# A change to a kernel

A Trainium2 kernel in Tile for eight cores. Each change is traced through the code before it is run; then its result is given, and at the end why.

## The inputs

From the reference program:

~~~python
kernel_name = 'mk_prb_d1_jaxref_r8_b4c78d'
~~~

The reference program's inputs, by name, type and shape, before any split over the cores:

~~~text
L0_attn_x: bfloat16 [1, 1024, 512]
L0_attn_in_proj_w: bfloat16 [18560, 512]
L0_attn_conv_w: bfloat16 [10240, 1, 4]
L0_attn_conv_b: bfloat16 [10240]
L0_attn_dt_bias: bfloat16 [128]
L0_attn_A_log: bfloat16 [128]
L0_attn_D: bfloat16 [128]
L0_attn_norm_w: bfloat16 [8192]
L0_attn_out_proj_w: bfloat16 [512, 8192]
L0_ffn_base_W: bfloat16 [512, 512]
L0_ffn_router_W: bfloat16 [8, 512]
L0_ffn_lora_A: bfloat16 [8, 512, 16]
L0_ffn_lora_B: bfloat16 [8, 16, 512]
~~~

## The kernel

This version passes the check below.

~~~python
from concourse import mybir
import concourse.bass as bass
from concourse.kernels.custom_comms.mesh import tile_mesh_einops_device, tile_mesh_allgather_device
BF = mybir.dt.bfloat16
F32 = mybir.dt.float32
AF = mybir.ActivationFunctionType
OP = mybir.AluOpType
AX = mybir.AxisListType
GRP = [list(range(8))]
EPS = 1e-5
NB, TB = 4, 256
NZ = 8
NBIG = 11
NWARM = 13
def input_shard_spec():
    ax = ("core_a", "core_b", "hbm")
    return {
        "L0_attn_dt_bias": (ax,),
        "L0_attn_A_log": (ax,),
        "L0_attn_D": (ax,),
        "L0_attn_norm_w": (ax,),
        "L0_attn_out_proj_w": (None, ax),
        "L0_ffn_base_W": (ax, None),
        "L0_ffn_lora_B": (None, None, ax),
    }
def kernel(tc, ins, outs):
    nc = tc.nc
    out = outs[0]
    x = ins["L0_attn_x"]
    W = ins["L0_attn_in_proj_w"]
    pid = nc.sync.partition_id()
    pg = nc.gpsimd.partition_id()
    with (
        tc.sbuf_pool(name="cst", bufs=1) as cst,
        tc.sbuf_pool(name="wk", bufs=2) as wk,
        tc.psum_pool(name="pm", bufs=2) as pm,
        tc.psum_pool(name="pd", bufs=2) as pd,
        tc.tile_pool(name="dr", bufs=1, space=bass.MemoryType.DRAM) as dr,
    ):
        def mmps(dtype=F32, n=512):
            return pm.tile([128, n], dtype, tag="mm", name="mm")
        def big():
            return wk.tile([128, 2590], BF, tag="big", name="big", bufs=NBIG)
        x_sb = cst.tile([128, NZ, 512], BF, name="x_sb")
        for q in range(4):
            nc.scalar.dma_start(out=x_sb[:, 2 * q:2 * q + 2, :], in_=x[0, 256 * q:256 * q + 256, :].rearrange("(q p) d -> p q d", p=128))
        WT = cst.tile([128, 4, 2304], BF, name="WT")
        WX = cst.tile([128, 4, 224], BF, name="WX")
        for a, n in ((0, 256), (256, 256), (512, 512)):
            nc.sync.dma_start_transpose(out=WT[:, :, a:a + n], in_=W[bass.ds(pid * 1024 + (8192 + a), n), :])
        nc.sync.dma_start_transpose(out=WT[:, :, 1024:1152], in_=W[bass.ds(pid * 128 + 16384, 128), :])
        nc.sync.dma_start_transpose(out=WT[:, :, 1152:1280], in_=W[bass.ds(pid * 128 + 17408, 128), :])
        nc.sync.dma_start_transpose(out=WX[:, :, 192:208], in_=W[bass.ds(pid * 16 + 18432, 16), :])
        nc.sync.dma_start_transpose(out=WX[:, :, 128:192], in_=ins["L0_ffn_base_W"][:, :])
        NST = 10 + 8
        stage = cst.tile([NST, 128], BF, name="stage")
        cb = ins["L0_attn_conv_b"]
        cw = ins["L0_attn_conv_w"]
        cwst = big()[0:10, 0:512].rearrange("p (c k) -> p c k", k=4)
        rst = big()[0:8, 0:512]
        Dst = cst.tile([8, 2], BF, name="Dst")
        alog = cst.tile([128, 16], BF, name="alog")
        dtb = cst.tile([128, 16], BF, name="dtb")
        lB = cst.tile([128, 64], BF, name="lB")
        xcol = cst.tile([128, NZ, 64], BF, name="xcol")
        def params_a():
            nc.gpsimd.dma_start(out=stage[0:8, :], in_=cb[bass.ds(pg * 1024, 1024)].rearrange("(a c) -> a c", c=128))
            nc.gpsimd.dma_start(out=stage[8:10, :], in_=cb[8192:10240].rearrange("(a g c) -> a g c", a=2, c=128)[:, bass.ds(pg, 1), :].rearrange("a g c -> a (g c)"))
            nc.gpsimd.dma_start(out=cwst[0:8, :, :], in_=cw[bass.ds(pg * 1024, 1024), 0, :].rearrange("(a c) k -> a c k", c=128))
            nc.gpsimd.dma_start(out=cwst[8:10, :, :], in_=cw[8192:10240, 0, :].rearrange("(a g c) k -> a g c k", a=2, c=128)[:, bass.ds(pg, 1), :, :].rearrange("a g c k -> a (g c) k"))
            nc.gpsimd.dma_start(out=rst, in_=ins["L0_ffn_router_W"][:, :])
        def params_l(k):
            nc.gpsimd.dma_start(
                out=WX[:, k, 0:128].rearrange("p (e r) -> p e r", e=8),
                in_=ins["L0_ffn_lora_A"][:, 128 * k:128 * k + 128, :].rearrange("e p r -> p e r"),
            )
        def params_b():
            nc.gpsimd.dma_start(out=dtb[:], in_=ins["L0_attn_dt_bias"][None, :].to_broadcast([128, 16]))
            nc.gpsimd.dma_start(out=alog[:], in_=ins["L0_attn_A_log"][None, :].to_broadcast([128, 16]))
            nc.gpsimd.dma_start(out=stage[10:18, :], in_=ins["L0_attn_norm_w"][:].rearrange("(a c) -> a c", c=128))
            nc.gpsimd.dma_start(out=Dst[:], in_=ins["L0_attn_D"][:].rearrange("(a c) -> a c", c=2))
            nc.gpsimd.dma_start(out=lB[:], in_=ins["L0_ffn_lora_B"][:, :, :].rearrange("e r c -> (e r) c"))
            nc.gpsimd.dma_start(out=xcol[:], in_=x[0, :, bass.ds(pg * 64, 64)].rearrange("(z p) c -> p z c", p=128))
        xnT = cst.tile([128, 4, NZ * 128], BF, name="xnT")
        def ln_stats(q):
            mv = wk.tile([128, 2, 2], F32, name="mv")
            rs = wk.tile([128, 2], F32, name="rs")
            for j in range(2):
                st = wk.tile([128, 6], F32, name="st")
                nc.vector.bn_stats(out=st[:], in_=x_sb[:, 2 * q + j, :])
                nc.vector.bn_aggr(out=mv[:, j, :], in_=st[:])
            nc.vector.tensor_scalar(rs[:], mv[:, :, 1], EPS, None, op0=OP.add)
            nc.gpsimd.tensor_tensor(rs[:], rs[:], mhalf[:], op=OP.pow)
            return mv, rs
        def ln_norm(q, mv, rs):
            for j in range(2):
                t = 2 * q + j
                nc.vector.tensor_scalar(x_sb[:, t, :], x_sb[:, t, :], mv[:, j, 0:1], rs[:, j:j + 1], op0=OP.subtract, op1=OP.mult)
                pt_ = mmps(BF, 512)
                for k in range(4):
                    nc.tensor.transpose(out=pt_[:, 128 * k:128 * k + 128], in_=x_sb[:, t, 128 * k:128 * k + 128], identity=ident[:])
                nc.scalar.activation(xnT[:, :, 128 * t:128 * t + 128], pt_[:].rearrange("p (k t) -> p k t", k=4), AF.Copy)
        us = {}
        hsc = {}
        sg = {}
        xTs = {}
        BT = cst.tile([128, NB, 2, 128], BF, name="BT")
        GRPS = ((0, 4), (4, 4), (8, 2))
        def pair():
            return pd.tile([128, 4, TB], F32, tag="df", name="df")
        def u_start(b):
            u = big()[:].rearrange("p (c t) -> p c t", c=10)
            us[b] = u
            if b == 0:
                nc.vector.memset(u[:, :, 0:3], 0.0)
            else:
                nc.vector.tensor_copy(u[:, :, 0:3], us[b - 1][:, :, TB:TB + 3])
        def u_grp(b, gi):
            t0 = TB * b
            c0, n = GRPS[gi]
            ps = pair()
            for j in range(n):
                ct = c0 + j
                for k in range(4):
                    nc.tensor.matmul(ps[:, j, :], lhsT=WT[:, k, 128 * ct:128 * ct + 128], rhs=xnT[:, k, t0:t0 + TB], start=(k == 0), stop=(k == 3))
            if b < 2:
                nc.scalar.activation(us[b][:, c0:c0 + n, 3:3 + TB], ps[:, 0:n, :], AF.Copy)
            else:
                nc.vector.tensor_copy(us[b][:, c0:c0 + n, 3:3 + TB], ps[:, 0:n, :])
        def ph_u(b):
            if b:
                u_start(b)
            for gi in range(3):
                u_grp(b, gi)
        stks = {}
        def ph_stk(b):
            u = us[b]
            for i in range(4):
                st_ = big()
                sv = st_[:, 0:2560].rearrange("p (c t) -> p c t", c=10)
                stks[b, i] = sv
                for k in range(4):
                    nc.sync.dma_start(out=sv[32 * k:32 * k + 32, :, :], in_=u[32 * i:32 * i + 32, :, k:k + TB])
        def conv_grp(b, gi):
            if gi == 2:
                hsc[b] = wk.tile([128, 10, TB], BF, name="hsc", bufs=4)
            h = hsc[b]
            c0, n = GRPS[gi]
            ps = pair()
            for j in range(n):
                ct = c0 + j
                for i in range(4):
                    nc.tensor.matmul(ps[32 * i:32 * i + 32, j, :], lhsT=CW[:, 4 * ct + i, :], rhs=stks[b, i][:, ct, :], start=True, stop=True, tile_position=(0, 32 * i))
            for j in range(n):
                ct = c0 + j
                nc.scalar.activation(h[:, ct, :], ps[:, j, :], AF.Silu, bias=par[:, ct:ct + 1])
        def ph_xT(b):
            h = hsc[b]
            nc.sync.dma_start_transpose(out=BT[:, b, :, :], in_=h[:, 8, :])
            xT = big()[:, 0:2048].rearrange("p (c t) -> p c t", c=16)
            xTs[b] = xT
            nc.sync.dma_start_transpose(out=xT, in_=h[:, 0:8, :].rearrange("p c t -> p (c t)"))
        CBs = {}
        def ph_cb(b):
            h = hsc[b]
            for zz in range(2):
                cs = slice(128 * zz, 128 * zz + 128)
                pc = mmps()
                nc.tensor.matmul(pc[:, 0:128], lhsT=h[:, 8, cs], rhs=h[:, 9, cs], start=True, stop=True)
                cb_ = wk.tile([128, 128], BF, name="CBm", bufs=8)
                nc.vector.tensor_copy(cb_[:], pc[:, 0:128])
                CBs[2 * b + zz] = cb_
        xdts = {}
        xws = {}
        def ph_xdt(b):
            for zz in range(2):
                z = 2 * b + zz
                xv = xTs[b].rearrange("p (c z) q -> p c z q", z=2)[:, :, zz, :].rearrange("p c (e q) -> p c e q", e=2)
                xdt = wk.tile([128, 16, 64], BF, name="xdt", bufs=8)
                xdts[z] = xdt
                nc.vector.tensor_tensor(xdt[:].rearrange("p (c e) q -> p c e q", e=2), xv, dt[:, z, :].rearrange("p (c e) -> p c e", e=2)[:, :, :, None].to_broadcast([128, 8, 2, 64]), op=OP.mult)
                if z < NZ - 1:
                    xw = wk.tile([128, 16, 64], BF, name="xw", bufs=7)
                    xws[z] = xw
                    nc.gpsimd.tensor_tensor(xw[:], xdt[:], ex3[:, 0, z, :, None].to_broadcast([128, 16, 64]), op=OP.mult)
        def gate_grp(b, gp):
            t0 = TB * b
            if gp == 0:
                sg[b] = wk.tile([128, 8, TB], BF, name="sg", bufs=4)
            ps = pair()
            for j in range(4):
                c0 = 1280 + 128 * (4 * gp + j)
                for k in range(4):
                    nc.tensor.matmul(ps[:, j, :], lhsT=WT[:, k, c0:c0 + 128], rhs=xnT[:, k, t0:t0 + TB], start=(k == 0), stop=(k == 3))
            nc.scalar.activation(sg[b][:, 4 * gp:4 * gp + 4, :], ps[:], AF.Silu)
        exs = cst.tile([128, NZ, 24], F32, name="exs")
        exb = cst.tile([128, NZ, 192], BF, name="exb")
        def extras(t):
            ps = mmps()
            for k in range(4):
                nc.tensor.matmul(ps[:, 0:216], lhsT=xnT[:, k, 128 * t:128 * t + 128], rhs=WX[:, k, 0:216], start=(k == 0), stop=(k == 3))
            nc.vector.tensor_copy(exs[:, t, :], ps[:, 192:216])
            nc.vector.tensor_copy(exb[:, t, :], ps[:, 0:192])
        with tc.manual_schedule():
            wz = big()
            nc.vector.memset(wz[:, 0:512], 0.0)
            u_start(0)
            ident = cst.tile([128, 128], BF, name="ident")
            nc.gpsimd.memset(ident[:], 1.0)
            nc.gpsimd.affine_select(out=ident[:], in_=ident[:], pattern=[[-1, 128]], compare_op=OP.is_equal, fill=0.0, base=0, channel_multiplier=1)
            mhalf = cst.tile([128, 2], F32, name="mhalf")
            nc.gpsimd.memset(mhalf[:], -0.5)
            pz = mmps()
            for _ in range(NWARM):
                nc.tensor.matmul(pz[:], lhsT=wz[:, 0:128], rhs=wz[:, 0:512], start=True, stop=True)
            params_a()
            m0 = ln_stats(0)
            params_l(0)
            m1 = ln_stats(1)
            ln_norm(0, *m0)
            params_l(1)
            params_l(2)
            m2 = ln_stats(2)
            ln_norm(1, *m1)
            params_l(3)
            m3 = ln_stats(3)
            params_b()
            ph_u(0)
            nc.sync.dma_start_transpose(out=WT[:, :, 1280:2304], in_=W[bass.ds(pid * 1024, 1024), :])
            ph_stk(0)
            ln_norm(2, *m2)
            ln_norm(3, *m3)
            tri = cst.tile([128, 128], F32, name="tri")
            nc.gpsimd.memset(tri[:], 1.0)
            nc.gpsimd.affine_select(out=tri[:], in_=tri[:], pattern=[[1, 128]], compare_op=OP.is_ge, fill=0.0, base=0, channel_multiplier=-1)
            trig = cst.tile([128, 128], F32, name="trig")
            nc.gpsimd.memset(trig[:], 1.0)
            nc.gpsimd.affine_select(out=trig[:], in_=trig[:], pattern=[[-1, 128]], compare_op=OP.is_gt, fill=0.0, base=0, channel_multiplier=1)
            ones32 = cst.tile([128, 128], F32, name="ones32")
            nc.gpsimd.memset(ones32[:], 1.0)
            ones1 = cst.tile([128, 1], BF, name="ones1")
            nc.gpsimd.memset(ones1[:], 1.0)
            pref = cst.tile([128, 8], F32, name="pref")
            for e in range(8):
                nc.gpsimd.memset(pref[:, e:e + 1], float(8 - e))
            dmod = cst.tile([128, 32], BF, name="dmod")
            nc.gpsimd.memset(dmod[:], 1.0)
            for g in range(4):
                s = slice(32 * g, 32 * g + 32)
                nc.gpsimd.affine_select(out=dmod[s, :], in_=dmod[s, :], pattern=[[-1, 32]], compare_op=OP.is_equal, fill=0.0, base=0, channel_multiplier=1)
            sel = big()[:, 0:512].rearrange("p (i k r) -> p i k r", i=4, k=4)
            nc.gpsimd.tensor_copy(sel, ident[:].rearrange("p (i r) -> p i r", i=4)[:, :, None, :].to_broadcast([128, 4, 4, 32]))
            ph_u(1)
            pr = mmps(BF, 512)
            for k in range(4):
                nc.tensor.transpose(out=pr[:, 8 * k:8 * k + 8], in_=rst[:, 128 * k:128 * k + 128], identity=ident[:8, :8])
            nc.vector.tensor_copy(WX[:, :, 208:216], pr[:, 0:32].rearrange("p (k e) -> p k e", k=4))
            pp = mmps(BF, 1024)
            nc.tensor.transpose(out=pp[:, 0:NST], in_=stage[:], identity=ident[:NST, :NST])
            Dex = cst.tile([8, 2, 64], BF, name="Dex")
            nc.vector.tensor_copy(Dex[:], Dst[:, :, None].to_broadcast([8, 2, 64]))
            nc.tensor.transpose(out=pp[:, 18:26], in_=Dex[:].rearrange("p a b -> p (a b)"), identity=ident[:8, :8])
            for k in range(4):
                nc.tensor.transpose(out=pp[:, 32 + 10 * k:42 + 10 * k], in_=cwst[:, :, k], identity=ident[:10, :10])
            par = cst.tile([128, 26], F32, name="par")
            nc.vector.tensor_copy(par[:], pp[:, 0:26])
            cwc = cst.tile([128, 4, 10], BF, name="cwc")
            nc.vector.tensor_copy(cwc[:], pp[:, 32:72].rearrange("p (k c) -> p k c", k=4))
            pw = mmps()
            for i in range(4):
                nc.tensor.matmul(pw[:, 40 * i:40 * i + 40], lhsT=sel[:, i, :, :], rhs=cwc[:], start=True, stop=True)
            W4 = cst.tile([128, 10, 4], BF, name="W4")
            for k in range(4):
                s = slice(32 * k, 32 * k + 32)
                nc.vector.tensor_copy(W4[s, :, :].rearrange("p c i -> p i c"), pw[s, 0:160].rearrange("p (i k c) -> p i k c", i=4, k=4)[:, :, k, :])
            CW = cst.tile([128, 40, 32], BF, name="CW")
            nc.vector.tensor_tensor(CW[:], W4[:].rearrange("p c i -> p (c i)")[:, :, None].to_broadcast([128, 40, 32]), dmod[:, None, :].to_broadcast([128, 40, 32]), op=OP.mult)
            dgD = cst.tile([128, 8, 128], BF, name="dgD")
            for ct in range(8):
                nc.vector.tensor_scalar(dgD[:, ct, :], ident[:], par[:, 18 + ct:19 + ct], None, op0=OP.mult)
            for t in range(NZ):
                extras(t)
            def sm(name, dt_=F32, shape=(128, NZ, 16)):
                return cst.tile(list(shape), dt_, name=name)
            lg = exs[:, :, 16:24]
            shp = [128, NZ, 8]
            def rt(name, s=shp):
                return cst.tile(list(s), F32, name=name)
            m1 = rt("m1", (128, NZ)); m2 = rt("m2", (128, NZ)); km = rt("km", (128, NZ))
            key = rt("key"); s1 = rt("s1"); s2 = rt("s2"); l2 = rt("l2")
            e21 = rt("e21", (128, NZ)); w1 = rt("w1", (128, NZ)); w2 = rt("w2", (128, NZ))
            bc = lambda t_: t_[:, :, None].to_broadcast(shp)
            prb = pref[:, None, :].to_broadcast(shp)
            v = sm("v")
            nc.vector.tensor_tensor(v[:], exs[:, :, 0:16], dtb[:, None, :].to_broadcast([128, NZ, 16]), op=OP.add)
            na = sm("na")
            nc.vector.scalar_tensor_tensor(na[:], v[:], -1.0, v[:], op0=OP.mult, op1=OP.min)
            nc.vector.tensor_reduce(out=m1[:], in_=lg, axis=AX.X, op=OP.max)
            nc.vector.tensor_tensor(key[:], lg, bc(m1), op=OP.is_equal)
            nc.vector.tensor_tensor(key[:], key[:], prb, op=OP.mult)
            nc.vector.tensor_reduce(out=km[:], in_=key[:], axis=AX.X, op=OP.max)
            nc.vector.tensor_tensor(s1[:], key[:], bc(km), op=OP.is_equal)
            nc.vector.scalar_tensor_tensor(l2[:], s1[:], -3.0e38, lg, op0=OP.mult, op1=OP.add)
            nc.vector.tensor_reduce(out=m2[:], in_=l2[:], axis=AX.X, op=OP.max)
            nc.vector.tensor_tensor(e21[:], m2[:], m1[:], op=OP.subtract)
            Aex = cst.tile([128, 16], F32, name="Aex")
            nc.scalar.activation(Aex[:], alog[:], AF.Exp)
            nc.scalar.activation(na[:], na[:], AF.Exp)
            nc.scalar.activation(e21[:], e21[:], AF.Exp)
            nc.scalar.activation(na[:], na[:], AF.Ln, bias=1.0)
            dt = sm("dt")
            nc.vector.scalar_tensor_tensor(dt[:], v[:], 0.0, na[:], op0=OP.max, op1=OP.add)
            nc.vector.tensor_scalar(dt[:], dt[:], 100.0, None, op0=OP.min)
            Adt = sm("Adt")
            nc.vector.scalar_tensor_tensor(Adt[:], dt[:], -1.0, Aex[:, None, :].to_broadcast([128, NZ, 16]), op0=OP.mult, op1=OP.mult)
            Adf = Adt[:].rearrange("p z h -> p (z h)")
            La = cst.tile([128, 2, NZ, 128], BF, name="La")
            nc.gpsimd.memset(La[0:64], 0.0)
            nc.gpsimd.memset(La[64:128], 1.0)
            for lh in range(2):
                nc.gpsimd.affine_select(out=La[0:64, lh, 0, :], in_=La[0:64, lh, 0, :], pattern=[[-1, 128]], compare_op=OP.is_ge, fill=-3.0e38, base=64 * lh, channel_multiplier=1)
            nc.gpsimd.tensor_copy(La[0:64, :, 1:NZ, :], La[0:64, :, 0:1, :].to_broadcast([64, 2, NZ - 1, 128]))
            oh = cst.tile([128, 128], BF, name="oh")
            nc.gpsimd.tensor_copy(oh[0:64, 0:64], ident[0:64, 0:64])
            nc.gpsimd.tensor_copy(oh[0:64, 64:128], ident[0:64, 0:64])
            nc.gpsimd.memset(oh[64:128, :], -1.0)
            nc.gpsimd.affine_select(out=oh[64:128, 0:16], in_=oh[64:128, 0:16], pattern=[[-3, 16]], compare_op=OP.is_ge, fill=0.0, base=-3, channel_multiplier=1)
            nc.gpsimd.affine_select(out=oh[64:128, 0:16], in_=oh[64:128, 0:16], pattern=[[3, 16]], compare_op=OP.is_ge, fill=0.0, base=5, channel_multiplier=-1)
            Ras = []
            for i in range(2):
                Ra = cst.tile([128, 16, 128], BF, name=f"Ra{i}")
                nc.gpsimd.tensor_copy(Ra[0:64], oh[0:64, None, :].to_broadcast([64, 16, 128]))
                nc.gpsimd.tensor_copy(Ra[64:128], oh[64:128, 0:16, None].to_broadcast([64, 16, 128]))
                Ras.append(Ra)
            ph_u(2)
            ph_stk(1)
            pa = mmps()
            nc.tensor.matmul(pa[:, 0:128], lhsT=Adf, rhs=tri[:], start=True, stop=True)
            nc.tensor.matmul(pa[:, 128:256], lhsT=trig[:], rhs=Adf, start=True, stop=True)
            nc.tensor.matmul(pa[:, 256:384], lhsT=ones32[:], rhs=Adf, start=True, stop=True)
            a32 = cst.tile([128, 128], F32, name="a32")
            acc = cst.tile([128, 256], F32, name="acc")
            nc.vector.tensor_copy(a32[:], pa[:, 0:128])
            nc.vector.tensor_copy(acc[:], pa[:, 128:384])
            P3 = cst.tile([128, 3, 128], BF, name="P3")
            r1 = cst.tile([128, 128], F32, name="r1")
            hi_of = lambda t_: t_[:].bitcast(BF).rearrange("p (l two) -> p l two", two=2)[:, :, 1]
            nc.vector.tensor_copy(P3[:, 0, :], hi_of(a32))
            nc.vector.tensor_tensor(r1[:], a32[:], P3[:, 0, :], op=OP.subtract)
            nc.vector.tensor_copy(P3[:, 1, :], hi_of(r1))
            nc.vector.tensor_tensor(P3[:, 2, :], r1[:], P3[:, 1, :], op=OP.subtract)
            dp = dr.tile([128, 3, 128], BF, name="dp")
            dpe = dr.tile([128, 128], BF, name="dpe")
            nc.sync.dma_start(out=dp[:], in_=P3[:])
            dpv = dp[:].rearrange("(z h) q l -> (h q) z l", z=NZ)
            dpw = dp[:].rearrange("(z h) q l -> z q h l", z=NZ)
            nc.vector.tensor_tensor(key[:], l2[:], bc(m2), op=OP.is_equal)
            nc.vector.tensor_tensor(key[:], key[:], prb, op=OP.mult)
            nc.vector.tensor_reduce(out=km[:], in_=key[:], axis=AX.X, op=OP.max)
            nc.vector.tensor_tensor(s2[:], key[:], bc(km), op=OP.is_equal)
            nc.vector.tensor_scalar(w1[:], e21[:], 1.0, None, op0=OP.add)
            nc.vector.reciprocal(w1[:], w1[:])
            nc.vector.tensor_tensor(w2[:], e21[:], w1[:], op=OP.mult)
            nc.vector.tensor_tensor(s1[:], s1[:], bc(w1), op=OP.mult)
            nc.vector.tensor_tensor(s2[:], s2[:], bc(w2), op=OP.mult)
            nc.vector.tensor_tensor(s1[:], s1[:], s2[:], op=OP.add)
            nc.vector.tensor_scalar(s1[:], s1[:], 2.0, None, op0=OP.mult)
            midw = big()[:, 0:1024].rearrange("p (z t) -> p z t", z=NZ)
            for z in range(NZ):
                nc.gpsimd.tensor_tensor(midw[:, z, :].rearrange("p (e r) -> p e r", e=8), exb[:, z, 0:128].rearrange("p (e r) -> p e r", e=8), s1[:, z, :, None].to_broadcast([128, 8, 16]), op=OP.mult)
            gate_grp(0, 0)
            conv_grp(0, 2)
            gate_grp(0, 1)
            conv_grp(0, 0)
            gate_grp(1, 0)
            conv_grp(0, 1)
            ph_stk(2)
            ph_u(3)
            ph_cb(0)
            gate_grp(1, 1)
            conv_grp(1, 2)
            gate_grp(2, 0)
            conv_grp(1, 0)
            gate_grp(2, 1)
            conv_grp(1, 1)
            ph_cb(1)
            ex3 = cst.tile([128, 2, NZ, 16], F32, name="ex3")
            nc.scalar.activation(ex3[:].rearrange("p a z h -> p (a z h)"), acc[:], AF.Exp)
            eA = cst.tile([128, 128], BF, name="eA")
            nc.scalar.activation(eA[:], a32[:], AF.Exp)
            nc.sync.dma_start(out=dpe[:], in_=eA[:])
            ph_xT(0)
            ph_xT(1)
            pt_ = mmps(BF, 1024)
            for z in range(NZ):
                nc.tensor.transpose(out=pt_[:, 128 * z:128 * z + 128], in_=midw[:, z, :], identity=ident[:])
            midT = big()
            nc.vector.tensor_copy(midT[:, 0:1024], pt_[:])
            for lh in range(2):
                nc.sync.dma_start(out=La[67:115, lh, :, :], in_=dpv)
            def ra_load(z):
                nc.sync.dma_start(out=Ras[z % 2][64:67, :, :], in_=dpw[z])
            for z in range(2):
                ra_load(z)
            WoS = x_sb
            nc.sync.dma_start_transpose(out=WoS[:], in_=ins["L0_attn_out_proj_w"][:, :])
            ph_xdt(0)
            gate_grp(3, 0)
            conv_grp(2, 2)
            gate_grp(3, 1)
            conv_grp(2, 0)
            pi = mmps()
            for z in range(NZ):
                nc.tensor.matmul(pi[:, 64 * z:64 * z + 64], lhsT=midT[:, 128 * z:128 * z + 128], rhs=lB[:], start=True, stop=True)
            ffx = cst.tile([128, NZ, 64], F32, name="ffx")
            nc.vector.tensor_tensor(ffx[:], pi[:].rearrange("p (z c) -> p z c", z=NZ), exb[:, :, 128:192], op=OP.add)
            nc.gpsimd.tensor_tensor(ffx[:], ffx[:], xcol[:], op=OP.add)
            conv_grp(2, 1)
            ph_stk(3)
            ph_cb(2)
            ph_xdt(1)
            for ct in range(8):
                nc.vector.tensor_scalar(WoS[:, ct, :], WoS[:, ct, :], par[:, 10 + ct:11 + ct], None, op0=OP.mult)
            ph_xT(2)
            WTf = WT[:].rearrange("p k c -> p (k c)")
            Es = {}
            Ms = {}
            Css = {}
            pts = {}
            rgs = {}
            ys = {}
            g2s = {}
            st8 = {"S": None, "Sd": None}
            def eab(z):
                return WTf[:, 2048 * (z % 2):2048 * (z % 2) + 2048]
            def eab_load(z):
                nc.sync.dma_start(out=eab(z), in_=dpe[16 * z:16 * z + 16, :].rearrange("h l -> (h l)")[None, :].to_broadcast([128, 2048]))
            def exps(z):
                E = big()
                Ev = E[:, 0:2048].rearrange("p (h l) -> p h l", h=16)
                Es[z] = Ev
                Ra = Ras[z % 2]
                for hg in range(2):
                    df = pair()
                    dv = df[:].rearrange("p (a b) t -> p a (b t)", a=2)
                    for lh in range(2):
                        nc.tensor.matmul(dv[:, lh, :], lhsT=La[0:115, lh, z, :], rhs=Ra[0:115, 8 * hg:8 * hg + 8, 64 * lh:64 * lh + 64], start=True, stop=True)
                    nc.scalar.activation(Ev[:, 8 * hg:8 * hg + 8, :].rearrange("p h (a l) -> p a h l", a=2), dv.rearrange("p a (h l) -> p a h l", h=8), AF.Exp)
                if z + 2 < NZ:
                    ra_load(z + 2)
            def mk(z, part):
                b, zz = divmod(z, 2)
                if part == 0:
                    M = big()
                    Mv = M[:, 0:2048].rearrange("p (h l) -> p h l", h=16)
                    Ms[z] = Mv
                    nc.vector.tensor_tensor(Mv, Es[z], CBs[z][:, None, :].to_broadcast([128, 16, 128]), op=OP.mult)
                elif z > 0:
                    Cs = WTf[:, 4096 + 2048 * (z % 2):6144 + 2048 * (z % 2)].rearrange("p (h l) -> p h l", h=16)
                    Css[z] = Cs
                    nc.vector.tensor_tensor(Cs, eab(z).rearrange("p (h l) -> p h l", h=16), hsc[b][:, 9, 128 * zz:128 * zz + 128][:, None, :].to_broadcast([128, 16, 128]), op=OP.mult)
            def ymm(z):
                b, zz = divmod(z, 2)
                cs = slice(128 * zz, 128 * zz + 128)
                h = hsc[b]
                pys = [pm.tile([128, 4, 128], F32, tag="y", name="py") for _ in range(2)]
                for ct in range(8):
                    py = pys[ct // 4]
                    nc.tensor.matmul(py[:, ct % 4, :], lhsT=dgD[:, ct, :], rhs=h[:, ct, cs], start=(ct % 4 == 0), stop=False, skip_group_check=True)
                for ct in range(8):
                    py = pys[ct // 4]
                    for e in range(2):
                        hd = 2 * ct + e
                        nc.tensor.matmul(py[64 * e:64 * e + 64, ct % 4, :], lhsT=xdts[z][:, hd, :], rhs=Ms[z][:, hd, :], start=False, stop=(z == 0 and ct % 4 == 3), tile_position=(0, 64 * e), skip_group_check=True)
                if z > 0:
                    S = st8["S"]
                    for ct in range(8):
                        py = pys[ct // 4]
                        for e in range(2):
                            hd = 2 * ct + e
                            nc.tensor.matmul(py[64 * e:64 * e + 64, ct % 4, :], lhsT=S[:, hd, :], rhs=Css[z][:, hd, :], start=False, stop=(ct % 4 == 3), tile_position=(0, 64 * e), skip_group_check=True)
                y = xnT[:, z % 2, :].rearrange("p (c t) -> p c t", c=8)
                ys[z] = y
                for hf in range(2):
                    nc.vector.tensor_tensor(y[:, 4 * hf:4 * hf + 4, :], pys[hf][:], sg[b][:, 4 * hf:4 * hf + 4, cs], op=OP.mult)
                g2 = xnT[:, 2 + z % 2, :].rearrange("p (c t) -> p c t", c=8)
                g2s[z] = g2
                nc.scalar.activation(g2, y, AF.Square)
            def states(z):
                b, zz = divmod(z, 2)
                Sn = wk.tile([128, 16, 64], BF, name="S")
                for hf in range(2):
                    pst = mmps()
                    nc.tensor.matmul(pst[:], lhsT=BT[:, b, zz, :], rhs=xws[z][:, 8 * hf:8 * hf + 8, :], start=True, stop=True)
                    o = Sn[:, 8 * hf:8 * hf + 8, :]
                    pv = pst[:].rearrange("p (h q) -> p h q", h=8)
                    if z == 0:
                        nc.vector.tensor_copy(o, pv)
                    else:
                        nc.vector.tensor_tensor(o, pv, st8["Sd"][:, 8 * hf:8 * hf + 8, :], op=OP.add)
                st8["S"] = Sn
                if z + 1 < NZ - 1:
                    Sd = WTf[:, 8192:9216].rearrange("p (h q) -> p h q", h=16)
                    nc.gpsimd.tensor_tensor(Sd, Sn[:], ex3[:, 1, z + 1, :, None].to_broadcast([128, 16, 64]), op=OP.mult)
                    st8["Sd"] = Sd
            def stat(z):
                b, zz = divmod(z, 2)
                pq = mmps()
                for ct in range(8):
                    nc.tensor.matmul(pq[:, 0:1], lhsT=g2s[z][:, ct, :], rhs=ones1[:], start=(ct == 0), stop=(ct == 7))
                rg = wk.tile([128, 1], F32, name="rg")
                nc.vector.tensor_scalar(rg[:], pq[:, 0:1], 1.0 / 1024, EPS, op0=OP.mult, op1=OP.add)
                nc.gpsimd.tensor_tensor(rg[:], rg[:], mhalf[:, 0:1], op=OP.pow)
                rgs[z] = rg
            def outp(z):
                b, zz = divmod(z, 2)
                rg = rgs[z]
                po = mmps()
                for ct in range(8):
                    nc.tensor.matmul(po[:], lhsT=ys[z][:, ct, :], rhs=WoS[:, ct, :], start=(ct == 0), stop=(ct == 7))
                if zz == 0:
                    pts[b] = wk.tile([128, 8, 2, 64], BF, name="pt")
                nc.scalar.activation(pts[b][:, :, zz, :], po[:].rearrange("p (s f) -> p s f", s=8), AF.Copy, scale=rg[:, 0:1])
            rsds = {}
            def reduce(b):
                rsd = wk.tile([128, 128], BF, name="rsd")
                rsds[b] = rsd
                tile_mesh_einops_device(tc, rsd[:], pts[b][:].rearrange("p s z f -> p (s z f)"), reduce="R p (S f) -> S p f", op=OP.add, replica_groups=GRP)
            def gather(b):
                fin = wk.tile([128, 2, 64], BF, name="fin")
                nc.vector.tensor_tensor(fin[:], rsds[b][:].rearrange("p (z f) -> p z f", z=2), ffx[:, 2 * b:2 * b + 2, :], op=OP.add)
                og = wk.tile([128, 2, 512], BF, name="og", bufs=1)
                tile_mesh_allgather_device(tc, og[:], fin[:], "R p z f -> S p z (R f)", replica_groups=GRP)
                nc.sync.dma_start(out=out[0, TB * b:TB * b + TB, :].rearrange("(z p) d -> p z d", p=128), in_=og[:])
            exps(0)
            eab_load(1)
            mk(0, 0)
            exps(1)
            eab_load(2)
            for z in range(NZ):
                if z + 2 < NZ:
                    exps(z + 2)
                if z < NZ - 1:
                    states(z)
                if z + 1 < NZ:
                    mk(z + 1, 0)
                if z > 0:
                    stat(z - 1)
                if z + 1 < NZ:
                    mk(z + 1, 1)
                if z >= 4 and z % 2 == 0:
                    gather(z // 2 - 2)
                if z >= 3 and z % 2 == 1:
                    reduce(z // 2 - 1)
                ymm(z)
                if z + 3 < NZ:
                    eab_load(z + 3)
                if z > 0:
                    outp(z - 1)
                if z == 0:
                    ph_xdt(2)
                if z == 1:
                    conv_grp(3, 2)
                    conv_grp(3, 0)
                    conv_grp(3, 1)
                    ph_cb(3)
                    ph_xT(3)
                    ph_xdt(3)
            stat(NZ - 1)
            gather(2)
            outp(NZ - 1)
            reduce(3)
            gather(3)
~~~

## The check

Each version is built for the chip and then run in the instruction-level simulator with its race detector on. The run must end, and the outputs must be finite and agree with the reference within bounds. A version can fail by a data race, a semaphore race, a deadlock, NaN or inf, wrong values, a read of memory that it has not written, or a refusal by the build. The simulator fills memory that was never written with NaN and refuses most reads of bytes that still belong to an earlier tile. Tile gives a tile its slot at its first write; tiles of one tag take their slots in the order in which the code first writes them, while other ready work may be reordered; a deadlock over slots is found when the kernel is built.

## Change 1, to the kernel above

~~~diff
--- before.py
+++ after.py
@@ -11,7 +11,7 @@
 NB, TB = 4, 256
 NZ = 8
 NBIG = 11
-NWARM = 13
+NWARM = 16
 def input_shard_spec():
     ax = ("core_a", "core_b", "hbm")
     return {
@@ -142,11 +142,11 @@
                 for k in range(4):
                     nc.sync.dma_start(out=sv[32 * k:32 * k + 32, :, :], in_=u[32 * i:32 * i + 32, :, k:k + TB])
         def conv_grp(b, gi):
-            if gi == 2:
+            if gi == 4:
                 hsc[b] = wk.tile([128, 10, TB], BF, name="hsc", bufs=4)
             h = hsc[b]
-            c0, n = GRPS[gi]
-            ps = pair()
+            c0, n = 2 * gi, 2
+            ps = mmps()[:].rearrange("p (c t) -> p c t", c=2)
             for j in range(n):
                 ct = c0 + j
                 for i in range(4):
@@ -210,9 +210,11 @@
             nc.gpsimd.affine_select(out=ident[:], in_=ident[:], pattern=[[-1, 128]], compare_op=OP.is_equal, fill=0.0, base=0, channel_multiplier=1)
             mhalf = cst.tile([128, 2], F32, name="mhalf")
             nc.gpsimd.memset(mhalf[:], -0.5)
-            pz = mmps()
-            for _ in range(NWARM):
-                nc.tensor.matmul(pz[:], lhsT=wz[:, 0:128], rhs=wz[:, 0:512], start=True, stop=True)
+            pz = pm.tile([128, 512], F32, tag="y", name="pz")
+            def warm(n):
+                for _ in range(n):
+                    nc.tensor.matmul(pz[:], lhsT=wz[:, 0:128], rhs=wz[:, 0:512], start=True, stop=True)
+            warm(NWARM)
             params_a()
             m0 = ln_stats(0)
             params_l(0)
@@ -221,13 +223,14 @@
             params_l(1)
             params_l(2)
             m2 = ln_stats(2)
+            warm(2)
             ln_norm(1, *m1)
             params_l(3)
             m3 = ln_stats(3)
             params_b()
             ph_u(0)
+            ph_stk(0)
             nc.sync.dma_start_transpose(out=WT[:, :, 1280:2304], in_=W[bass.ds(pid * 1024, 1024), :])
-            ph_stk(0)
             ln_norm(2, *m2)
             ln_norm(3, *m3)
             tri = cst.tile([128, 128], F32, name="tri")
@@ -250,36 +253,14 @@
                 nc.gpsimd.affine_select(out=dmod[s, :], in_=dmod[s, :], pattern=[[-1, 32]], compare_op=OP.is_equal, fill=0.0, base=0, channel_multiplier=1)
             sel = big()[:, 0:512].rearrange("p (i k r) -> p i k r", i=4, k=4)
             nc.gpsimd.tensor_copy(sel, ident[:].rearrange("p (i r) -> p i r", i=4)[:, :, None, :].to_broadcast([128, 4, 4, 32]))
-            ph_u(1)
             pr = mmps(BF, 512)
             for k in range(4):
                 nc.tensor.transpose(out=pr[:, 8 * k:8 * k + 8], in_=rst[:, 128 * k:128 * k + 128], identity=ident[:8, :8])
             nc.vector.tensor_copy(WX[:, :, 208:216], pr[:, 0:32].rearrange("p (k e) -> p k e", k=4))
-            pp = mmps(BF, 1024)
-            nc.tensor.transpose(out=pp[:, 0:NST], in_=stage[:], identity=ident[:NST, :NST])
-            Dex = cst.tile([8, 2, 64], BF, name="Dex")
-            nc.vector.tensor_copy(Dex[:], Dst[:, :, None].to_broadcast([8, 2, 64]))
-            nc.tensor.transpose(out=pp[:, 18:26], in_=Dex[:].rearrange("p a b -> p (a b)"), identity=ident[:8, :8])
-            for k in range(4):
-                nc.tensor.transpose(out=pp[:, 32 + 10 * k:42 + 10 * k], in_=cwst[:, :, k], identity=ident[:10, :10])
-            par = cst.tile([128, 26], F32, name="par")
-            nc.vector.tensor_copy(par[:], pp[:, 0:26])
-            cwc = cst.tile([128, 4, 10], BF, name="cwc")
-            nc.vector.tensor_copy(cwc[:], pp[:, 32:72].rearrange("p (k c) -> p k c", k=4))
-            pw = mmps()
-            for i in range(4):
-                nc.tensor.matmul(pw[:, 40 * i:40 * i + 40], lhsT=sel[:, i, :, :], rhs=cwc[:], start=True, stop=True)
-            W4 = cst.tile([128, 10, 4], BF, name="W4")
-            for k in range(4):
-                s = slice(32 * k, 32 * k + 32)
-                nc.vector.tensor_copy(W4[s, :, :].rearrange("p c i -> p i c"), pw[s, 0:160].rearrange("p (i k c) -> p i k c", i=4, k=4)[:, :, k, :])
-            CW = cst.tile([128, 40, 32], BF, name="CW")
-            nc.vector.tensor_tensor(CW[:], W4[:].rearrange("p c i -> p (c i)")[:, :, None].to_broadcast([128, 40, 32]), dmod[:, None, :].to_broadcast([128, 40, 32]), op=OP.mult)
-            dgD = cst.tile([128, 8, 128], BF, name="dgD")
-            for ct in range(8):
-                nc.vector.tensor_scalar(dgD[:, ct, :], ident[:], par[:, 18 + ct:19 + ct], None, op0=OP.mult)
             for t in range(NZ):
                 extras(t)
+            u_start(1)
+            u_grp(1, 0)
             def sm(name, dt_=F32, shape=(128, NZ, 16)):
                 return cst.tile(list(shape), dt_, name=name)
             lg = exs[:, :, 16:24]
@@ -308,6 +289,27 @@
             nc.scalar.activation(na[:], na[:], AF.Exp)
             nc.scalar.activation(e21[:], e21[:], AF.Exp)
             nc.scalar.activation(na[:], na[:], AF.Ln, bias=1.0)
+            pp = mmps(BF, 1024)
+            nc.tensor.transpose(out=pp[:, 0:NST], in_=stage[:], identity=ident[:NST, :NST])
+            Dex = cst.tile([8, 2, 64], BF, name="Dex")
+            nc.vector.tensor_copy(Dex[:], Dst[:, :, None].to_broadcast([8, 2, 64]))
+            nc.tensor.transpose(out=pp[:, 18:26], in_=Dex[:].rearrange("p a b -> p (a b)"), identity=ident[:8, :8])
+            for k in range(4):
+                nc.tensor.transpose(out=pp[:, 32 + 10 * k:42 + 10 * k], in_=cwst[:, :, k], identity=ident[:10, :10])
+            par = cst.tile([128, 26], F32, name="par")
+            nc.vector.tensor_copy(par[:], pp[:, 0:26])
+            cwc = cst.tile([128, 4, 10], BF, name="cwc")
+            nc.vector.tensor_copy(cwc[:], pp[:, 32:72].rearrange("p (k c) -> p k c", k=4))
+            pw = mmps()
+            for i in range(4):
+                nc.tensor.matmul(pw[:, 40 * i:40 * i + 40], lhsT=sel[:, i, :, :], rhs=cwc[:], start=True, stop=True)
+            W4 = cst.tile([128, 10, 4], BF, name="W4")
+            for k in range(4):
+                s = slice(32 * k, 32 * k + 32)
+                nc.vector.tensor_copy(W4[s, :, :].rearrange("p c i -> p i c"), pw[s, 0:160].rearrange("p (i k c) -> p i k c", i=4, k=4)[:, :, k, :])
+            u_grp(1, 1)
+            u_grp(1, 2)
+            ph_stk(1)
             dt = sm("dt")
             nc.vector.scalar_tensor_tensor(dt[:], v[:], 0.0, na[:], op0=OP.max, op1=OP.add)
             nc.vector.tensor_scalar(dt[:], dt[:], 100.0, None, op0=OP.min)
@@ -332,16 +334,18 @@
                 nc.gpsimd.tensor_copy(Ra[0:64], oh[0:64, None, :].to_broadcast([64, 16, 128]))
                 nc.gpsimd.tensor_copy(Ra[64:128], oh[64:128, 0:16, None].to_broadcast([64, 16, 128]))
                 Ras.append(Ra)
-            ph_u(2)
-            ph_stk(1)
+            u_start(2)
+            u_grp(2, 0)
             pa = mmps()
             nc.tensor.matmul(pa[:, 0:128], lhsT=Adf, rhs=tri[:], start=True, stop=True)
             nc.tensor.matmul(pa[:, 128:256], lhsT=trig[:], rhs=Adf, start=True, stop=True)
             nc.tensor.matmul(pa[:, 256:384], lhsT=ones32[:], rhs=Adf, start=True, stop=True)
             a32 = cst.tile([128, 128], F32, name="a32")
-            acc = cst.tile([128, 256], F32, name="acc")
             nc.vector.tensor_copy(a32[:], pa[:, 0:128])
-            nc.vector.tensor_copy(acc[:], pa[:, 128:384])
+            ex3 = cst.tile([128, 2, NZ, 16], F32, name="ex3")
+            nc.scalar.activation(ex3[:].rearrange("p a z h -> p (a z h)"), pa[:, 128:384], AF.Exp)
+            eA = cst.tile([128, 128], BF, name="eA")
+            nc.scalar.activation(eA[:], pa[:, 0:128], AF.Exp)
             P3 = cst.tile([128, 3, 128], BF, name="P3")
             r1 = cst.tile([128, 128], F32, name="r1")
             hi_of = lambda t_: t_[:].bitcast(BF).rearrange("p (l two) -> p l two", two=2)[:, :, 1]
@@ -352,8 +356,16 @@
             dp = dr.tile([128, 3, 128], BF, name="dp")
             dpe = dr.tile([128, 128], BF, name="dpe")
             nc.sync.dma_start(out=dp[:], in_=P3[:])
+            nc.sync.dma_start(out=dpe[:], in_=eA[:])
             dpv = dp[:].rearrange("(z h) q l -> (h q) z l", z=NZ)
             dpw = dp[:].rearrange("(z h) q l -> z q h l", z=NZ)
+            CW = cst.tile([128, 40, 32], BF, name="CW")
+            nc.vector.tensor_tensor(CW[:], W4[:].rearrange("p c i -> p (c i)")[:, :, None].to_broadcast([128, 40, 32]), dmod[:, None, :].to_broadcast([128, 40, 32]), op=OP.mult)
+            dgD = cst.tile([128, 8, 128], BF, name="dgD")
+            for ct in range(8):
+                nc.vector.tensor_scalar(dgD[:, ct, :], ident[:], par[:, 18 + ct:19 + ct], None, op0=OP.mult)
+            u_grp(2, 1)
+            u_grp(2, 2)
             nc.vector.tensor_tensor(key[:], l2[:], bc(m2), op=OP.is_equal)
             nc.vector.tensor_tensor(key[:], key[:], prb, op=OP.mult)
             nc.vector.tensor_reduce(out=km[:], in_=key[:], axis=AX.X, op=OP.max)
@@ -369,59 +381,59 @@
             for z in range(NZ):
                 nc.gpsimd.tensor_tensor(midw[:, z, :].rearrange("p (e r) -> p e r", e=8), exb[:, z, 0:128].rearrange("p (e r) -> p e r", e=8), s1[:, z, :, None].to_broadcast([128, 8, 16]), op=OP.mult)
             gate_grp(0, 0)
+            conv_grp(0, 4)
+            conv_grp(0, 0)
+            gate_grp(0, 1)
+            conv_grp(0, 1)
             conv_grp(0, 2)
-            gate_grp(0, 1)
-            conv_grp(0, 0)
             gate_grp(1, 0)
-            conv_grp(0, 1)
+            conv_grp(0, 3)
             ph_stk(2)
-            ph_u(3)
-            ph_cb(0)
-            gate_grp(1, 1)
-            conv_grp(1, 2)
-            gate_grp(2, 0)
-            conv_grp(1, 0)
-            gate_grp(2, 1)
-            conv_grp(1, 1)
-            ph_cb(1)
-            ex3 = cst.tile([128, 2, NZ, 16], F32, name="ex3")
-            nc.scalar.activation(ex3[:].rearrange("p a z h -> p (a z h)"), acc[:], AF.Exp)
-            eA = cst.tile([128, 128], BF, name="eA")
-            nc.scalar.activation(eA[:], a32[:], AF.Exp)
-            nc.sync.dma_start(out=dpe[:], in_=eA[:])
             ph_xT(0)
-            ph_xT(1)
-            pt_ = mmps(BF, 1024)
-            for z in range(NZ):
-                nc.tensor.transpose(out=pt_[:, 128 * z:128 * z + 128], in_=midw[:, z, :], identity=ident[:])
-            midT = big()
-            nc.vector.tensor_copy(midT[:, 0:1024], pt_[:])
             for lh in range(2):
                 nc.sync.dma_start(out=La[67:115, lh, :, :], in_=dpv)
             def ra_load(z):
                 nc.sync.dma_start(out=Ras[z % 2][64:67, :, :], in_=dpw[z])
             for z in range(2):
                 ra_load(z)
+            gate_grp(1, 1)
+            ph_u(3)
+            ph_cb(0)
+            pt_ = mmps(BF, 1024)
+            for z in range(NZ):
+                nc.tensor.transpose(out=pt_[:, 128 * z:128 * z + 128], in_=midw[:, z, :], identity=ident[:])
+            midT = big()
+            nc.vector.tensor_copy(midT[:, 0:1024], pt_[:])
+            conv_grp(1, 4)
+            conv_grp(1, 0)
+            gate_grp(2, 0)
+            conv_grp(1, 1)
+            conv_grp(1, 2)
+            gate_grp(2, 1)
+            conv_grp(1, 3)
+            ph_cb(1)
+            ph_xT(1)
+            ph_stk(3)
             WoS = x_sb
             nc.sync.dma_start_transpose(out=WoS[:], in_=ins["L0_attn_out_proj_w"][:, :])
             ph_xdt(0)
             gate_grp(3, 0)
+            conv_grp(2, 4)
+            conv_grp(2, 0)
+            gate_grp(3, 1)
+            conv_grp(2, 1)
             conv_grp(2, 2)
-            gate_grp(3, 1)
-            conv_grp(2, 0)
             pi = mmps()
             for z in range(NZ):
                 nc.tensor.matmul(pi[:, 64 * z:64 * z + 64], lhsT=midT[:, 128 * z:128 * z + 128], rhs=lB[:], start=True, stop=True)
             ffx = cst.tile([128, NZ, 64], F32, name="ffx")
             nc.vector.tensor_tensor(ffx[:], pi[:].rearrange("p (z c) -> p z c", z=NZ), exb[:, :, 128:192], op=OP.add)
             nc.gpsimd.tensor_tensor(ffx[:], ffx[:], xcol[:], op=OP.add)
-            conv_grp(2, 1)
-            ph_stk(3)
+            conv_grp(2, 3)
             ph_cb(2)
             ph_xdt(1)
             for ct in range(8):
                 nc.vector.tensor_scalar(WoS[:, ct, :], WoS[:, ct, :], par[:, 10 + ct:11 + ct], None, op0=OP.mult)
-            ph_xT(2)
             WTf = WT[:].rearrange("p k c -> p (k c)")
             Es = {}
             Ms = {}
@@ -558,11 +570,14 @@
                 if z > 0:
                     outp(z - 1)
                 if z == 0:
+                    ph_xT(2)
                     ph_xdt(2)
                 if z == 1:
-                    conv_grp(3, 2)
+                    conv_grp(3, 4)
                     conv_grp(3, 0)
                     conv_grp(3, 1)
+                    conv_grp(3, 2)
+                    conv_grp(3, 3)
                     ph_cb(3)
                     ph_xT(3)
                     ph_xdt(3)
~~~

### Trace

1. Hunks in order.
- `NWARM = 16`: more warm-up matmuls.
- `conv_grp`: five groups of two channel tiles; PSUM moves from tag `df` (`pair()`, two banks) to tag `mm` (one bank); `hsc[b]` is made at `gi == 4`.
- `pz` moves to tag `y`; `warm(2)` is added before `ln_norm(1, ...)`.
- `ph_stk(0)` precedes the gate-weight transpose on the sync queue.
- `ph_u(1)` and `ph_u(2)` are split into `u_start`/`u_grp`; `pp`, `par`, `cwc`, `pw`, `W4` move later, and `CW`, `dgD` later still.
- `ph_stk(1)` moves before `dt`. `acc` goes; `ex3` and `eA` are read from `pa`; `dpe` is stored earlier.
- `ph_xT(0)` and the La/Ra loads move before `ph_u(3)`; `midT` moves after `ph_cb(0)`; `ph_stk(3)` goes before `ph_xdt(0)` and `conv_grp(2, ...)`; `ph_xT(2)` moves into z == 0. Tag `big` (11 slots) is touched throughout.

2. Convolution shapes. Groups 4, 0, 1, 2, 3 give c0 = 8, 0, 2, 4, 6, so all ten tiles are covered and `hsc[b]` exists at the first call. The view `rearrange("p (c t) -> p c t", c=2)` is [128, 2, 256], 2 KiB, one bank. Each matmul is `start=True, stop=True` on its own quadrant and columns. The Trainium skill's PSUM page says `first_mm` clears written-bits, not data, and nothing here accumulates afterwards. The values stand.

3. PSUM space: `mm` 2 banks, `y` 2, `df` 2 × 2. That is 8 of 8, unchanged. `pz` holds one `y` slot until `warm(2)`; the first `py` comes much later, in `ymm(0)`. Closed.

4. Moved reads. Is `par` written before `bias=par[...]`? `nc.vector.tensor_copy(par[:], pp[:, 0:26])` precedes every `conv_grp`. `W4` precedes `CW`, and `CW` precedes `conv_grp(0, 4)`. `ex3` precedes `ph_xdt(0)`; `eA` precedes its store to `dpe`, which precedes `eab_load(1)`. The pa columns 128:384 are what `acc` held, and ScalarE may read PSUM. VectorE copies `a32` from the same bank, and Tile serializes two engines within one PSUM tile. `La[67:115]` is loaded after the Pool memsets. These reads all have writers.

5. Tag `mv`/`rs`, two slots: stats 0, 1, norm 0, stats 2, norm 1, stats 3. `warm(2)` does not disturb that.

6. Tag `big`, first trips, in first-write order: wz, u0, cwst, rst, stk0 ×4, sel, u1 make 10. `ph_stk(1)` needs four more. By then wz is finished after `warm(2)`, u0 after `u_start(1)`, rst after `pr`, and cwst and sel after `pp` and `pw`. Live: stk0 ×4, u1, stk1 ×4 = 9. `u_start(2)` makes 10, and u1 then retires. midw: stk0 ×4, stk1 ×4, u2, midw = 10. Fits.

7. Middle trips. The five `conv_grp(0, ...)` calls retire stk0, leaving stk1 ×4, u2, midw = 6. `ph_stk(2)` brings 10. `ph_xT(0)` now runs `xT = big()...`, and its transpose into xT0 makes 11. Next is `ph_u(3)`, whose `u_start(3)` does `nc.vector.tensor_copy(u[:, :, 0:3], us[b - 1][:, :, TB:TB + 3])`. u3 is a twelfth tile.

8. Can any of the eleven retire without u3?
- u2 is read by this very copy, so it cannot.
- stk1 is read by `conv_grp(1, 4)` and later, all written after `ph_u(3)`.
- stk2 is read by `conv_grp(2, ...)`, later still.
- xT0 is read by `ph_xdt(0)`, later.
- midw is read by the `pt_` transposes, which this change leaves after `ph_u(3)` and `ph_cb(0)`.

In the old order xT0 came after `ph_u(3)`, so u3 was exactly the eleventh.

9. Could another engine run ahead and free midw? On PE, `u_grp(3, 0)` and `u_grp(3, 1)` take both `df` slots. `u_grp(3, 2)` needs the first back, and that is released by `nc.vector.tensor_copy(us[b][:, c0:c0 + n, 3:3 + TB], ...)`, which writes u3. PE is therefore held before the midw transposes. On VectorE the CBm copies of `ph_cb(0)` stand behind `u_start(3)`; `pt_` is the third `mm` tile after the two `pc`, so it also needs one of those copies. In written engine order the cycle closes: u3 slot → midw release → PE past `u_grp(3, 2)` → VectorE copy into u3.

10. Escape: if ready work is moved ahead on both engines, `ph_cb(0)` and the transposes run first, midw retires and u3 gets its slot. The code stands under `tc.manual_schedule()`, which suggests written order; its internals are not printed.

11. Later: before `ph_stk(3)` the live tiles are xT0, xT1, u3, midT, stk2 ×4 = 8. Four stk3 tiles make 12. The fourth waits for xT0, which `ph_xdt(0)` on VectorE and Pool frees after it in the text. Engines running separately could pass this; a strictly ordered allocation could not. It is a second overcommitment of the same tag.

12. Loop: with `ph_xT(2)` at the end of z == 0, live are at most stk3 ×4, M0, E1, E2, M1, xT2, and the convolution of block 3 retires stk3 at z == 1. This fits.

13. Weighing. No wrong value, unwritten read or illegal operand was found. The first fault met is the twelfth `big` tile at `u_start(3)`, a slot cycle in the written engine order, followed by the overcommitment at `ph_stk(3)`. The forecast is a deadlock over slots, found at build; the remaining doubt is how far ready work may be moved ahead.

Verdict before the run: it deadlocks (chance of passing: 24 in 100).

### Result

The version deadlocked.

~~~text
concourse.bass_interp.DeadlockException: Deadlock detected!
Tile df_874 (needed by I-875, InstMatmult from kernel.py::125) is waiting for a slot of tag 'df' (without tag= or offset=, a tile's tag is its name) of pool 'pd' (bufs=2); all of that tag's slots are held by df_838, df_856.
Tile big_836 (needed by I-837, InstTensorCopy from kernel.py::117) is waiting for a slot of tag 'big' (without tag= or offset=, a tile's tag is its name) of pool 'wk' (bufs=11); all of that tag's slots are held by big_533, big_538, big_543, big_548, big_580, big_670, big_791, big_796, big_801, big_806, big_812.
If the tiles on a line above must be live at the same time, raise bufs= for their tag or give some of them another tag.
Core 0, ins I-855, InstTensorCopy from kernel.py::129 deadlocked waiting for instruction I-837, InstTensorCopy from kernel.py::117 to start in instruction I-855
Core 0, ins I-873, InstTensorCopy from kernel.py::129 deadlocked waiting for instruction I-855, InstTensorCopy from kernel.py::129 to start in instruction I-873
Core 0, ins I-876, InstMatmult from kernel.py::125 deadlocked waiting for instruction I-875, InstMatmult from kernel.py::125 to start in instruction I-876
Core 0, ins I-877, InstMatmult from kernel.py::125 deadlocked waiting for instruction I-876, InstMatmult from kernel.py::125 to start in instruction I-877
Core 0, ins I-881, InstMatmult from kernel.py::125 deadlocked waiting for instruction I-880, InstMatmult from concourse/kernel
~~~

## Trying a fix

Steps 7 to 9 hold: `big_836`, awaited by I-837, is u3 in `u_start(3)`, likely behind `big_812` as xT0; `df_874` is `u_grp(3, 2)`. The repair must let u2 retire before xT0. Step 11 needs `ph_xdt(0)` before `ph_stk(3)`.

~~~diff
--- before.py
+++ after.py
@@ -390,4 +390,5 @@
             conv_grp(0, 3)
             ph_stk(2)
+            u_start(3)
             ph_xT(0)
             for lh in range(2):
@@ -398,5 +399,6 @@
                 ra_load(z)
             gate_grp(1, 1)
-            ph_u(3)
+            for gi in range(3):
+                u_grp(3, gi)
             ph_cb(0)
             pt_ = mmps(BF, 1024)
@@ -414,8 +416,8 @@
             ph_cb(1)
             ph_xT(1)
+            ph_xdt(0)
             ph_stk(3)
             WoS = x_sb
             nc.sync.dma_start_transpose(out=WoS[:], in_=ins["L0_attn_out_proj_w"][:, :])
-            ph_xdt(0)
             gate_grp(3, 0)
             conv_grp(2, 4)
~~~

With stk1, stk2, u2 and midw live, u3 is the eleventh tile; its copy retires u2 and xT0 takes that slot. midT reuses midw's slot after the transposes. Before `ph_stk(3)` stk2, u3, midT and xT1 make seven, so four more fit exactly. Each engine keeps its old order except that `u_start(3)` comes earlier on VectorE. The counts leave no spare slot, and a value fault hidden behind the deadlock remains the risk. Chance of passing: 85 in 100.

The patched version passed the check.

The run confirms that the slot cycle is cured for the check; the patched version was not run on a chip. It gives up text orders of the change, among them xT0's first write before `u_start(3)`, and `ph_stk(3)` before `ph_xdt(0)`. "The repair must let u2 retire before xT0" is too strong: by the code, writing the `conv_grp(1, ...)` calls before `ph_u(3)` would retire stk1 and free slots for u3 as well; that was not run. "comes earlier on VectorE" is false: no VectorE instruction stood between the two places, so only the text order changes. "Step 11 needs" is unproven: no run tested that move alone, and it reorders no engine's instructions.

## Why change 1 failed

A tile past `bufs` can be placed only if some holder's last access can run without it. That rule decides the case; Tile's first-write order within the tag makes u3 the tile past `bufs`. Before the change `ph_u(3)` preceded `ph_xT(0)`, so u3 was the eleventh `big` tile, and its copy from u2 let u2 retire before xT0 asked for a slot. The late `midw` transposes were harmless there.

On a chip. The build stops while the instructions are being ordered, so no program exists and nothing reaches a chip.

The trace in hindsight. Steps 7 to 9 decided it and hold. One detail is false: step 11 says "`ph_xdt(0)` on VectorE and Pool frees" xT0; only VectorE's `xdt` multiply reads it, while Pool's `xw` reads `xdt` and `ex3`.

Step 11's overcommitment was not reached in the failing run. The patched version writes `ph_xdt(0)` before `ph_stk(3)`, so its pass does not test it. By the code it closes no cycle: nothing that `ph_xdt(0)` needs waits for stk3, so xT0 can retire in either order. Step 10 rested on a guess about `tc.manual_schedule()`, whose internals are not printed; the result shows that no reordering rescued u3.

To carry over. When a change moves a tile's first write or last access among tiles sharing one tag, list the live tiles at each later first write, and for a tile past `bufs` check whether the last access of some holder can run without it, following engine order and other full tags such as `df`.
